# A change to a kernel

A Trainium2 kernel in raw Bass for eight cores. Each change is traced through the code before it is run; then its result is given, and at the end why.

## The inputs

From the reference program:

~~~python
kernel_name = 'mk_seq_postln_d2_jaxref_1024_30f440'
~~~

The reference program's inputs, by name, type and shape, before any split over the cores:

~~~text
L0_attn_x: float32 [8, 2048, 1024]
L0_attn_Wi: float32 [128, 1024]
L0_attn_bi: float32 [128]
L0_attn_Ws: float32 [128, 1024]
L0_attn_bs: float32 [128]
L0_attn_Wo: float32 [1024, 128]
L0_attn_bo: float32 [1024]
L0_attn_A: float32 [128, 128]
L0_attn_B: float32 [128, 128]
L0_attn_C: float32 [128, 128]
L0_ffn_gate_w: float32 [8, 1024]
L0_ffn_gate_b: float32 [8]
L0_ffn_w1: float32 [8, 1024, 4096]
L0_ffn_b1: float32 [8, 4096]
L0_ffn_w2: float32 [8, 4096, 1024]
L0_ffn_b2: float32 [8, 1024]
L1_attn_Wk: float32 [1024, 1024]
L1_attn_Wq: float32 [1024, 1024]
L1_attn_Wv: float32 [1024, 1024]
L1_attn_Wu: float32 [1024, 1024]
L1_attn_kln_w: float32 [64]
L1_attn_kln_b: float32 [64]
L1_attn_qln_w: float32 [64]
L1_attn_qln_b: float32 [64]
L1_ffn_W_r: float32 [1024, 1024]
L1_ffn_W_k: float32 [1024, 1024]
L1_ffn_W_v: float32 [1024, 1024]
L1_ffn_mu_r: float32 [1024]
L1_ffn_mu_k: float32 [1024]
~~~

## The kernel

This version passes the check below. Parts that the changes do not touch are left out, as marked.

~~~python
import numpy as np
import concourse.bass as bass
import concourse.mybir as mybir
from concourse.bass_utils import run_bass_kernel_spmd
F32 = mybir.dt.float32
BF16 = mybir.dt.bfloat16
I32 = mybir.dt.int32
U32 = mybir.dt.uint32
AF = mybir.ActivationFunctionType
ALU = mybir.AluOpType
AX = mybir.AxisListType
T = 2048
D = 1024
NE = 8
HEADS = 16
TS = 512
EPS = 1e-5
HALF = 1024
NHALF = 256
COPIED = [k % 2 == 0 and (k // 2) % 8 != 7 for k in range(NHALF)]
NCOPY = sum(COPIED)
KIND = [[K for K in range(2 * NHALF) if COPIED[K % NHALF] == c] for c in (False, True)]
TURN = {K: i for kind in KIND for i, K in enumerate(kind)}
YW = 2560
BLOB = {}
_o = 0
for _n, _w in (("bi", 1), ("bs", 1), ("b1", 256), ("b2", 64), ("ident", 128), ("iota", 8),
               ("pj", 8), ("gb", 8), ("mur", 8), ("muk", 8), ("qlw", 1), ("qlb", 1),
               ("klw", 1), ("klb", 1), ("gw", 64), ("eps", 1)):
    BLOB[_n] = (_o, _o + _w)
    _o += _w
NBLOB = _o
BBLOB = {"ident": 0, "tri": 128, "ones": 256, "maskA": 384, "maskB": 512, "blk": 640}
def build():
    nc = bass.Bass("TRN2", target_bir_lowering=False)
    def din(name, shape, dtype=F32):
        return nc.dram_tensor(name, list(shape), dtype, kind="ExternalInput").ap()
    def scratch(name, shape, dtype):
        return nc.dram_tensor(name, list(shape), dtype).ap()
# ... lines 40 to 51 left out
    out_d = nc.dram_tensor("out", [T, D], F32, kind="ExternalOutput").ap()
# ... lines 53 to 60 left out
    def place(name, shape, dtype, off):
        per = int(np.prod(shape[1:])) * mybir.dt.size(dtype)
        assert off % 32 == 0 and off + per <= 212832, (name, off, per)
        return nc.alloc_sbuf_tensor_at(name, list(shape), dtype, offset=base + off)[:]
    HT, YT, XE, RG, SM = 0, 65536, 147456, 163840, 188416
    blob = place("blob_s", [128, NBLOB], F32, SM + 16384)
    bblob = place("bblob_s", [128, 768], BF16, SM + 18816)
    def cst(name):
        a, b = BLOB[name]
        return blob[:, a:b]
    def bcst(name):
        return bblob[:, BBLOB[name]:BBLOB[name] + 128]
    identF, identB = cst("ident"), bcst("ident")
    tanh_bf = place("tanh_bf", [128, T], BF16, SM)
    u_bf = place("u_bf", [128, T], BF16, SM + 4096)
# ... lines 76 to 80 left out
    AT = place("AT_s", [128, 128], BF16, SM + 22400)
    BT = place("BT_s", [128, 128], BF16, SM + 22656)
# ... lines 83 to 101 left out
    GT = HT + 49152
    def gtile(name, i, shape):
        return place(name, [128] + shape, F32, GT + 256 * i)
# ... lines 105 to 141 left out
    AO = 163904
# ... lines 143 to 150 left out
    PT = [place("PT%d" % i, [128, 1024], BF16, 196672 + 2048 * i) for i in range(3)]
# ... lines 152 to 159 left out
    x3 = place("x3", [128, 16, D], F32, 32768)
    x3T = place("x3T", [128, 8, 2050], BF16, 98304)
    WkB = place("WkB", [128, 8, D], BF16, 131104)
    WvfB = place("WvfB", [128, 8, D], BF16, 147488)
    x3b = place("x3b", [128, D], BF16, 196672)
    dmx = place("dmx", [128, 8, TS], BF16, AO)
    xr = place("xr", [128, 8, TS], BF16, AO + 8192)
    xk = place("xk", [128, 8, TS], BF16, AO + 16384)
    ka = place("ka", [128, 8, TS], BF16, AO + 24576)
    rg = place("rg", [128, 4, D], BF16, 0)
    zo = [place("zo%d" % i, [128, D], F32, 8192 + 4096 * i) for i in range(2)]
    krl = [place("krl%d" % i, [128, TS], BF16, 196672 + 2048 + 1024 * i) for i in range(2)]
    ps_all = nc.psum_tensor("ps_all", [128, 4096], F32).__enter__()[:]
    ps_bf = ps_all.bitcast(BF16)
    def bank(i, n=1):
        return ps_all[:, i * TS:(i + n) * TS]
    def sem(name):
        return nc.alloc_semaphore(name=name)
    def ge(eng, s, n):
        if n > 0:
            eng.wait_ge(s, n)
    bar = sem("bar")
    def barrier(eng, n):
        eng.drain().then_inc(bar, 1)
        eng.wait_ge(bar, 5 * n)
    def regs_ap(t, ap, reg):
        x = t.lower_ap(ap)
        return mybir.PhysicalAccessPattern(ap=x.ap, offset=x.offset, dtype=x.dtype,
                                           memref=x.memref, memsetref=x.memsetref,
                                           shape_register=reg, bass_ap=x.bass_ap)
    def held(t, out, lhsT, rhs, start, stop, reg=None, shared=False):
        mov = t.lower_ap(rhs) if reg is None else regs_ap(t, rhs, reg)
        dst = t.lower_ap(out) if reg is None else regs_ap(t, out, reg)
        inst = mybir.InstMatmult(
            start_tensor_calc=start, stop_tensor_calc=stop, is_transpose=False,
            is_fmap_onezero=False, is_weight_onezero=False, tile_size=(128, 128),
            tile_position=(0, 0), ldweights=False,
            bass_skip_group_check=shared, name=nc.get_next_instruction_name(),
            engine=mybir.EngineType.PE, ins=[mov, t.lower_ap(lhsT)], outs=[dst])
        return t.add_instruction(inst)
    def set_extents(t, move_cls, n0, n1, one_r):
        slots = [one_r] * 16
        slots[4], slots[12] = n0, n1
        ids = [nc.lookup_reg("%s" % r.name).reg_id for r in slots]
        word = [178, 16] + [0] * 10 + [1, 2, 0, 0, 0, 1] + [0] * 14 + ids + [0] * 16
        uses = [mybir.RegisterAccess(regref=r.name, dtype=mybir.dt.int32) for r in slots]
        t.add_instruction(move_cls(
            name=nc.get_next_instruction_name(), engine=mybir.EngineType.PE,
            ins=[uses[0], uses[4], uses[12]], outs=[], isa_opcode=178, instr=word, verify=True,
            op_name="MoveShape", ant_isa_is_sequencer_only=True, shape_registers=[0, 1],
            dge=False, registers=uses))
    def free_address(eng, ins, value):
        head, last = ins.ins.outs[0].reg_ap_offset.rsplit("_", 1)
        for q in range(int(last) - 6, int(last) + 1):
            try:
                reg = nc.lookup_reg("%s_%d" % (head, q))
            except Exception:
                continue
            if reg.allocated:
                eng.free_register(type(value.val)("%s_%d" % (head, q), eng.engine))
# ... lines 220 to 242 left out
    def slot(K):
        return ring[COPIED[K % NHALF]][TURN[K] % 2]
    def wait_weights(t, K):
        t.wait_ge(wl[COPIED[K % NHALF]][TURN[K] % 2], 16 * (TURN[K] // 2 + 1))
    def wait_slot(eng, K):
        if TURN[K] >= 2:
            E, c = divmod(KIND[COPIED[K % NHALF]][TURN[K] - 2], 32)
            if c < 16:
                eng.wait_ge(hmm, 32 * E + 2 * c + 2)
            else:
                eng.wait_ge(ymm, 16 * E + c - 16 + 1)
    def first_two(P, copied):
        return [K for K in KIND[copied] if K // NHALF == P][:2]
    def cnt3(s, n):
        return (n - s + 2) // 3
    def tensor_program(t):
        def c_chunk(n):
            lo = n * TS
            cb = bank(6 + n % 2)
            t.matmul(cb, BT, u_bf[:, lo:lo + TS], start=True, stop=True)
            if n == 0:
                t.matmul(cb[:, 1:TS], AT, sp_bf[:, 0:TS - 1], start=False,
                         stop=True, skip_group_check=True).then_inc(mmc, 1)
            else:
                t.matmul(cb, AT, sp_bf[:, lo - 1:lo + TS - 1], start=False,
                         stop=True, skip_group_check=True).then_inc(mmc, 1)
        t.wait_ge(wsm, 96)
        for nt in range(4):
            lo = nt * TS
            t.wait_ge(xtl[nt], 16)
            ge(t, evu, nt - 1)
            for dk in range(8):
                mm = t.matmul(bank(nt % 2), WiB[:, dk, :], xTb[:, dk, lo:lo + TS],
                              start=(dk == 0), stop=(dk == 7))
            mm.then_inc(mmu, 1)
            ge(t, evs, nt - 1)
            ge(t, evb, nt - 1)
            for dk in range(8):
                mm = t.matmul(bank(2 + nt % 2), WsB[:, dk, :], xTb[:, dk, lo:lo + TS],
                              start=(dk == 0), stop=(dk == 7))
            mm.then_inc(mms, 1)
# ... lines 284 to 296 left out
        def scan_step(s):
            n = s // TS
            t.wait_ge(act, s)
            t.matmul(bank(6 + n % 2)[:, s % TS:s % TS + 1], AT, tanh_bf[:, s - 1:s],
                     start=False, stop=True, skip_group_check=True).then_inc(spe, 1)
        def route(P):
            t.wait_ge(stt, P + 1)
            for tt in range(8):
                n = 8 * P + tt
                lo = tt * 128
                ge(t, zev, n - 1)
                for j in range(2):
                    mm = t.matmul(bank(2 * (tt % 2) + j), state[P][:, lo:lo + 128],
                                  Mw[:, j * TS:(j + 1) * TS], start=True, stop=True)
                mm.then_inc(atm, 1)
            t.wait_ge(zev, 8 * P + 8)
            def gate_mm(tt):
                t.wait_ge(tev, 8 * P + tt + 1)
                for dk in range(8):
                    mm = t.matmul(bank(4)[:, tt * 8:tt * 8 + 8], x1T[tt % 2][:, dk, :],
                                  cst("gw")[:, dk * 8:dk * 8 + 8],
                                  start=(dk == 0), stop=(dk == 7))
                mm.then_inc(gmm, 1)
# ... lines 320 to 342 left out
        def experts(P):
            step = [HALF]
            def hook(w):
                if P == 0 and w % 4 == 3:
                    scan_step(step[0])
                    step[0] += 1
            def xe_tile(E, j):
                J = 8 * E + j
                t.wait_ge(xg[j % 4], 16 * (J // 4 + 1))
                ge(t, xel, J - 1)
                ps = ps_bf[:, (2 + j % 2) * D:(3 + j % 2) * D]
                for dk in range(8):
                    mm = t.transpose(ps[:, dk * 128:(dk + 1) * 128],
                                     xst[:, j % 4, dk * 128:(dk + 1) * 128], identB)
                mm.then_inc(xtp, 1)
            for j in range(8):
                xe_tile(8 * P, j)
            for e in range(8):
                E = 8 * P + e
# ... lines 362 to 387 left out
                for ob in range(8):
                    ge(t, yev, 2 * (8 * E + ob - 1))
                    y_ps = bank(4 if ob % 2 == 0 else 0, 2)
                    for hb in range(32):
# ... lines 392 to 403 left out
                        w += 1
                        if hb == 19 and e < 7:
                            xe_tile(E + 1, ob)
        def tail(P):
            for j in range(16):
                if j >= 2:
                    t.wait_ge(yca if j % 2 == 0 else ycv, 8 * P + j // 2)
                ps = bank(2 * (j % 2), 2)
                for ob in range(8):
                    mm = t.transpose(ps[:, ob * 128:(ob + 1) * 128],
                                     yT[:, ob, j * 128:(j + 1) * 128], identF)
                mm.then_inc(ttr, 1)
# ... lines 416 to 432 left out
    def scalar_program(a):
        off0, off1 = a.alloc_register("off0"), a.alloc_register("off1")
        a.wait_ge(cl, 32)
        for nt in range(4):
            lo = nt * TS
            a.wait_ge(evs, nt + 1)
            a.activation(sp_bf[:, lo:lo + TS], bank(2 + nt % 2), AF.Identity,
                         bias=cst("bs")).then_inc(evb, 1)
        a.wait_ge(mmM, 1)
        a.activation(Mw, bank(4, 2), AF.Copy).then_inc(evM, 1)
        a.wait_ge(mmc, 2)
        def scan_step(s):
            if s > 0:
                a.wait_ge(spe, s)
            a.activation(tanh_bf[:, s:s + 1], bank(6 + (s // TS) % 2)[:, s % TS:s % TS + 1],
                         AF.Tanh).then_inc(act, 1)
        for s in range(HALF):
            scan_step(s)
        def route(P):
            a.wait_ge(zag, 8 * (P + 1))
            a.activation(lnv, mv[:, :, 1], AF.Ln, bias=cst("eps")).then_inc(lvl, 1)
            a.wait_ge(lvl, P + 1)
            a.activation(rstd, lnv, AF.Exp, scale=-0.5).then_inc(lrs, 1)
# ... lines 456 to 465 left out
        def evict(n, tt):
            a.wait_ge(ttx, n + 1)
            ge(a, gmm, n - 1)
            a.activation(x1T[tt % 2].rearrange("p a b -> p (a b)"), bank(2 * (tt % 2), 2),
                         AF.Copy).then_inc(tev, 1)
        def experts(P):
            step = [HALF]
            def steps(k):
                if P == 0:
                    for _ in range(k):
                        scan_step(step[0])
                        step[0] += 1
            for e in range(8):
                E = 8 * P + e
# ... lines 480 to 486 left out
                for ob in range(8):
                    steps(8)
                    y_ps = bank(4 if ob % 2 == 0 else 0, 2)
                    b2 = cst("b2")[:, e * 8 + ob:e * 8 + ob + 1]
                    a.wait_ge(ymm, 16 * E + 2 * ob + 2)
                    ge(a, yev, 16 * E + 2 * ob)
                    cp = a.activation(yT[:, ob, bass.ds(s0, TS)], y_ps[:, 0:TS], AF.Identity,
                                      bias=b2)
                    cp.then_inc(yev, 1)
                    free_address(a, cp, s0)
                    a.wait_ge(yev, 16 * E + 2 * ob + 1)
                    cp = a.activation(yT[:, ob, bass.ds(s1, TS)], y_ps[:, TS:1024],
                                      AF.Identity, bias=b2)
                    cp.then_inc(yev, 1)
                    free_address(a, cp, s1)
                a.free_register(s0.val)
                a.free_register(s1.val)
        def tail(P):
            for j in range(0, 16, 2):
                J = 16 * P + j
                a.wait_ge(ttr, J + 1)
                ge(a, yst[J % 3], 16 * (J // 3))
                a.activation(ysb[J % 3], bank(0, 2), AF.Copy).then_inc(yca, 1)
        def comb(n):
            b = n % 2 if n >= 8 else 0
            a.wait_ge(cva, n + 1)
            a.activation(lnv[:, 0:1], mv[:, 0, 1:2], AF.Ln, bias=cst("eps")).then_inc(clg, 1)
            a.wait_ge(clg, n + 1)
            a.activation(rstd[:, 0:1], lnv[:, 0:1], AF.Exp, scale=-0.5).then_inc(crs, 1)
            a.wait_ge(cnm, n + 1)
            a.activation(cX1[b], cX1[b], AF.Identity, bias=nmr[:, 0:1],
                         scale=rstd[:, 0:1]).then_inc(cx2, 1)
# ... lines 519 to 535 left out
    def vector_program(v):
        v.memset(bank(4, 2), 0.0).then_inc(pz, 1)
        v.wait_ge(cl, 32)
        for nt in range(4):
            lo = nt * TS
            v.wait_ge(mmu, nt + 1)
            v.tensor_scalar_add(u_bf[:, lo:lo + TS], bank(nt % 2), cst("bi")).then_inc(evu, 1)
            v.wait_ge(mms, nt + 1)
            v.tensor_scalar_add(spf[nt // 2][:, lo % HALF:lo % HALF + TS], bank(2 + nt % 2),
                                cst("bs")).then_inc(evs, 1)
        v.wait_ge(evs, 4)
        def route(P):
# ... lines 548 to 551 left out
            for tt in range(8):
# ... lines 553 to 555 left out
                v.tensor_tensor(z8[:, tt, :], bank(2 * (tt % 2), 2), xt[tt % 2],
                                ALU.add).then_inc(zev, 1)
                v.wait_ge(zev, n + 1)
                v.bn_stats(bnst[:, tt, 0, :], z8[:, tt, 0:TS]).then_inc(zst, 1)
# ... lines 560 to 564 left out
            v.wait_ge(zag, 8 * (P + 1))
            v.scalar_tensor_tensor(nmr, mv[:, :, 0], -1.0, rstd, ALU.mult,
                                   ALU.mult).then_inc(lnm, 1)
            for tt in range(8):
                v.wait_ge(x1r, 8 * P + tt + 1)
                v.tensor_copy(out=x1b[:, tt, :], in_=z8[:, tt, :]).then_inc(x1c, 1)
            k = [28 * P]
            def nxt(ins):
                ins.then_inc(gch, 1)
                k[0] += 1
                v.wait_ge(gch, k[0])
            v.wait_ge(gmm, 8 * (P + 1))
            gb3 = cst("gb").rearrange("p (o e) -> p o e", o=1).to_broadcast([128, 8, 8])
            io3 = cst("iota").rearrange("p (o e) -> p o e", o=1).to_broadcast([128, 8, 8])
            lgp = bank(4)[:, 0:64].rearrange("p (t e) -> p t e", t=8)
            nxt(v.tensor_tensor(lg, lgp, gb3, ALU.add))
            nxt(v.reduce_max(grmx, lg, AX.X))
            nxt(v.tensor_tensor(lg, lg, grmx.to_broadcast([128, 8, 8]), ALU.subtract))
            v.wait_ge(gex, P + 1)
            nxt(v.reduce_sum(gsum, pp, AX.X))
            nxt(v.reciprocal(grec, gsum))
            nxt(v.tensor_tensor(pp, pp, grec.to_broadcast([128, 8, 8]), ALU.mult))
            for tt in range(8):
                v.max(top8[:, tt, :], pp[:, tt, :])
            nxt(v.drain())
            for tt in range(8):
                v.max_index(idx8[:, tt, :], top8[:, tt, :], pp[:, tt, :])
            v.tensor_copy(out=g12[:, P], in_=top8[:, :, 0:2])
            nxt(v.drain())
            nxt(v.tensor_copy(out=idf, in_=idx8[:, :, 0:2]))
            for q in range(2):
                v.tensor_tensor(oh[q], io3, idf[:, :, q:q + 1].to_broadcast([128, 8, 8]),
                                ALU.is_equal)
            nxt(v.drain())
            nxt(v.tensor_tensor(msk, oh[0], oh[1], ALU.add))
            nxt(v.memset(cum[:, 0, :], 0.0))
            v.tensor_copy(out=mskb, in_=msk.rearrange("p t e -> p (t e)"))
            for tt in range(8):
                v.wait_ge(gch, k[0])
                v.tensor_tensor(cum[:, tt + 1, :], cum[:, tt, :], msk[:, tt, :],
                                ALU.add).then_inc(ntr, 1)
                v.wait_ge(ntr, 9 * P + tt + 1)
            v.tensor_copy(out=cumb, in_=cum.rearrange("p t e -> p (t e)"))
            nxt(v.drain())
            v.wait_ge(rmm, P + 1)
            v.tensor_copy(out=rk, in_=bank(5)[:, 0:64].rearrange("p (t e) -> p t e", t=8))
            v.tensor_copy(out=ncnt, in_=bank(5)[:, 64:72])
            nxt(v.drain())
            nxt(v.tensor_tensor_scan(scum, ncnt, ncnt, 0.0, ALU.add, ALU.bypass))
            nxt(v.tensor_sub(sexc, scum, ncnt))
            nxt(v.tensor_scalar(tab2[:, 0, :], ncnt, 0.5, 0.25, ALU.mult, ALU.add))
            nxt(v.tensor_copy(out=half, in_=tab2[:, 0, :]))
            nxt(v.tensor_copy(out=tab2[:, 0, :], in_=half))
# ... lines 618 to 620 left out
            v.tensor_copy(out=tabf[:, 2, :], in_=sexc)
            nxt(v.drain())
            nxt(v.tensor_tensor(tab2[:, 1, :], sexc, tabf[:, 0, :], ALU.add))
            nxt(v.tensor_scalar_min(tabf[:, 3, :], tab2[:, 1, :], 2048.0))
            v.tensor_copy(out=ntab[:, P], in_=tabf)
            nxt(v.tensor_tensor(rkt, rk, sexc.rearrange("p (o e) -> p o e", o=1).to_broadcast(
                [128, 8, 8]), ALU.add))
            for q in range(2):
                v.wait_ge(gch, k[0])
                nxt(v.tensor_tensor(prod, oh[q], rkt, ALU.mult))
                v.reduce_sum(posf[:, q, :], prod, AX.X)
                v.drain()
            pj = cst("pj").rearrange("p (o j) -> p o j", o=1)
            for w in range(2):
                v.tensor_tensor(gixf[:, :, 4 * w:4 * w + 4],
                                pj[:, :, 0:4].to_broadcast([128, 8, 4]),
                                tabf[:, 2 + w, :].rearrange("p (e o) -> p e o", o=1).to_broadcast(
                                    [128, 8, 4]), ALU.add)
            nxt(v.drain())
            nxt(v.tensor_scalar_min(gixf, gixf, 2047.0))
            v.tensor_copy(out=gidx, in_=gixf)
            v.drain().then_inc(x1c, 1)
            v.wait_ge(x1c, 9 * (P + 1))
            v.tensor_copy(out=rpos[:, P], in_=posf.rearrange("p a b -> p (a b)"))
            v.drain().then_inc(gfin, 1)
            v.drain().then_inc(ntr, 1)
        def experts(P):
            def xe_tile(E, j):
                v.wait_ge(xtp, 8 * E + j + 1)
                v.tensor_copy(out=xeT[:, :, j * 128:(j + 1) * 128],
                              in_=ps_bf[:, (2 + j % 2) * D:(3 + j % 2) * D].rearrange(
                                  "p (c q) -> p c q", c=8)).then_inc(xel, 1)
            for j in range(8):
                xe_tile(8 * P, j)
            for e in range(8):
                E = 8 * P + e
                for hb in range(32):
                    v.wait_ge(hmm, 32 * E + hb + 1)
                    v.tensor_scalar(hT[:, hb, :], bank(2 if hb % 2 == 0 else 0, 2),
                                    cst("b1")[:, e * 32 + hb:e * 32 + hb + 1], 0.0,
                                    ALU.add, ALU.max).then_inc(hev, 1)
                if P == 1:
                    comb(e)
# ... lines 664 to 666 left out
        def tail(P):
            for j in range(1, 16, 2):
                J = 16 * P + j
                v.wait_ge(ttr, J + 1)
                ge(v, yst[J % 3], 16 * (J // 3))
                v.tensor_copy(out=ysb[J % 3], in_=bank(2, 2)).then_inc(ycv, 1)
        def comb(n):
# ... lines 674 to 677 left out
            v.wait_ge(gxl[b], 16 * (k + 1))
            v.scalar_tensor_tensor(cX1[b], cY1[b], g12[:, n // 8, i, 0:1], cX1[b], ALU.mult,
                                   ALU.add).then_inc(cz, 1)
            v.wait_ge(cz, 2 * n + 1)
            v.scalar_tensor_tensor(cX1[b], cY2[b], g12[:, n // 8, i, 1:2], cX1[b], ALU.mult,
                                   ALU.add).then_inc(cz, 1)
            v.wait_ge(cz, 2 * n + 2)
            v.bn_stats(bnst[:, 0, 0, :], cX1[b][:, 0:TS]).then_inc(cst_, 1)
# ... lines 686 to 690 left out
            v.wait_ge(cva, n + 1)
            v.scalar_tensor_tensor(nmr[:, 0:1], mv[:, 0, 0:1], -1.0, rstd[:, 0:1], ALU.mult,
                                   ALU.mult).then_inc(cnm, 1)
            v.wait_ge(cx2, n + 1)
            if n >= 8:
# ... lines 696 to 716 left out
    def sync_program(s):
# ... lines 718 to 720 left out
        def load_copy(K):
            wait_slot(s, K)
            i = TURN[K] % NCOPY
            if K < NHALF:
                s.wait_ge(cw[i % 4], 16 * (i // 4 + 1))
            s.dma_start(out=slot(K), in_=wb_d[i]).then_inc(wl[1][TURN[K] % 2], 16)
# ... lines 727 to 739 left out
        def experts(P):
            for e in range(8):
                E = 8 * P + e
                for c in range(32):
                    if c == 8 and P == 1:
                        if e > 0:
                            comb_store(e - 1)
                        comb_load(e)
                    K = 32 * E + c
                    if COPIED[K % NHALF] and K not in first_two(P, True):
                        load_copy(K)
            if P == 1:
                comb_store(7)
        def tail(P):
            for j in range(16):
                J = 16 * P + j
                s.wait_ge(yca if j % 2 == 0 else ycv, 8 * P + j // 2 + 1)
                s.dma_start(out=ys_d[P][j * 128:(j + 1) * 128, :],
                            in_=ysb[J % 3]).then_inc(yst[J % 3], 16)
            for i in range(3):
                s.wait_ge(yst[i], 16 * cnt3(i, 16 * (P + 1)))
        def comb_load(n):
            b = n % 2 if n >= 8 else 0
            k = n if n < 8 else (n - 8) // 2 + (8 if b == 0 else 0)
            ge(s, x2s[b], 16 * k)
            s.dma_start(out=cX1[b], in_=x1_d[n * 128:(n + 1) * 128, :]).then_inc(gxl[b], 16)
        def comb_store(n):
            b = n % 2 if n >= 8 else 0
            s.wait_ge(cx2, n + 1)
            s.wait_ge(cxb, n + 1)
            s.dma_start(out=x2_d[n * 128:(n + 1) * 128, :], in_=cX1[b]).then_inc(x2s[b], 16)
            s.dma_start(out=x2b_d[n * 128:(n + 1) * 128, :], in_=cXb[b]).then_inc(x2bs[b], 16)
# ... lines 772 to 800 left out
    def gpsimd_program(g):
        for dst, src in ((WiB, wi_d), (WsB, ws_d), (AT, at_d), (BT, bt_d), (Cb, c_d),
                         (WoB, wo_d)):
            if dst is WiB or dst is WsB:
                dst = dst.rearrange("p a b -> p (a b)")
            g.dma_start(out=dst, in_=src).then_inc(wsm, 16)
        for nt in range(4):
            g.dma_start(out=xTb[:, :, nt * TS:(nt + 1) * TS],
                        in_=xT_d[:, nt * TS:(nt + 1) * TS].rearrange(
                            "(c p) t -> p c t", p=128)).then_inc(xtl[nt], 16)
        def cast(i):
            if i >= 4:
                g.wait_ge(cw[i % 4], 16 * (i // 4))
            g.dma_start(out=wb_d[i], in_=w_d[KIND[True][i]]).then_inc(cw[i % 4], 16)
        def load_cast(K):
            wait_slot(g, K)
            g.dma_start(out=slot(K), in_=w_d[K % NHALF]).then_inc(wl[0][TURN[K] % 2], 16)
        def route(P):
            g.wait_ge(bol, 16 * (P + 1))
            for tt in range(8):
                n = 8 * P + tt
                g.wait_ge(xld[tt % 2], 16 * (n // 2 + 1))
                g.tensor_tensor(out=xt[tt % 2], in0=xt[tt % 2], in1=bo_bc,
                                op=ALU.add).then_inc(xbo, 1)
            g.wait_ge(gfin, P + 1)
            for tt in range(8):
# ... lines 827 to 833 left out
        def gather(n):
            b = n % 2 if n >= 8 else 0
            ge(g, cz, 2 * n - (2 if n > 8 else 0))
            for q, dst in ((0, cY1[b]), (1, cY2[b])):
                g.indirect_dma_start(
                    out=dst, out_offset=None, in_=ys_d[n // 8][:, :],
                    in_offset=bass.IndirectOffsetOnAxis(
                        ap=rpos[:, n // 8, q * 8 + n % 8:q * 8 + n % 8 + 1],
                        axis=0)).then_inc(gyl[b], 16)
        def rows(E, j):
            P, e = E // 8, E % 8
            J = 8 * E + j
            ge(g, xtp, J - 3)
            g.indirect_dma_start(
                out=xst[:, j % 4, :], out_offset=None, in_=xs_d[P][:, :],
                in_offset=bass.IndirectOffsetOnAxis(ap=gidx[:, e, j:j + 1],
                                                    axis=0)).then_inc(xg[j % 4], 16)
        def experts(P):
            for j in range(8):
                rows(8 * P, j)
            for e in range(8):
                E = 8 * P + e
                for c in range(32):
                    K = 32 * E + c
                    if not COPIED[K % NHALF] and K not in first_two(P, False):
                        load_cast(K)
                    if c == 3 and e < 7:
                        for j in range(4):
                            rows(E + 1, j)
                    if c == 7 and P == 1:
                        gather(e)
                    if c in (23, 25, 27, 29) and e < 7:
                        rows(E + 1, (c - 15) // 2)
        for K in first_two(0, False):
# ... lines 868 to 900 left out
    x3r = sem("x3_ready"); x3t = sem("x3_transposed"); x3ea = sem("x3T_act"); x3ed = sem("x3T_dve")
    dmr = sem("diff_ready"); xrr = sem("xr_ready"); xkr = sem("xk_ready")
    frm = sem("r_mm"); fre = sem("r_ready"); fkm = sem("k_mm"); fkr = sem("k_relu")
    fke = sem("k_ready"); fvm = sem("fv_mm"); fz = sem("z4_gated"); fz2 = sem("z4_made")
    f4s = sem("z4_stats"); f4a = sem("z4_aggr"); f4l = sem("l4_log"); f4r = sem("l4_rstd")
    f4n = sem("l4_nmr"); fo = sem("out_ready"); fst = [sem("fst0"), sem("fst1")]
    AIDX = [(qt, c) for qt in range(16) for c in range(qt // 4 + 1)]
    UNITS = []
# ... lines 909 to 911 left out
    XC = []
    for u_ in UNITS:
        XC.append((XC[-1] if XC else 0) + (2 if u_[2] else 1))
    NX = XC[-1]
    J_END = [max(i for i, u in enumerate(UNITS) if u[0] == j_) for j_ in range(4)]
    def xcount(U):
        return NX * (U // 20) + XC[U % 20]
    def first_slot(m):
        return range(2 * (m - 12), 2 * (m - 11)) if 12 <= m < 32 else range(0)
    def a_bank(h, i):
        return (6 if h % 8 == 0 else 0) + i % 2
    def a_slot(i):
        return range(40 * i // 16, 40 * (i + 1) // 16) if i < 16 else range(0)
    def layer1_tensor(t):
# ... lines 926 to 938 left out
        def var_mm(m):
            t.wait_ge(sqd, m + 1)
            ge(t, rsd, m - 1)
            t.matmul(bank(4 + m % 2), bcst("blk"), sqb[m % 2], start=True,
                     stop=True).then_inc(vvm, 1)
# ... lines 944 to 978 left out
        def a_rows(h):
            t.wait_ge(mcr, h + 1)
            t.transpose(bank(0)[0:16, 0:128], mcol, identF).then_inc(mtr, 1)
        def s_unit(h, i):
            U = 20 * h + i
# ... lines 984 to 1000 left out
        def pv_unit(h, i):
            U = 20 * h + i
# ... lines 1003 to 1018 left out
                t.wait_ge(nrd, 32)
                t.wait_ge(xpd, 8 * NX)
                t.wait_ge(mlr, 8)
            project(hf)
            a_rows(8 * hf)
            for h in range(8 * hf, 8 * hf + 8):
                more = h % 8 != 7
                for i in range(20):
                    s_unit(h, i)
                    if more:
                        for x in a_slot(i):
                            a_chunk(h + 1, x)
                        if i == 17:
                            a_rows(h + 1)
                    if i > 0:
                        pv_unit(h, i - 1)
                pv_unit(h, 19)
        t.wait_ge(wul, 16)
        t.wait_ge(nrd, 64)
        t.wait_ge(xpd, 16 * NX)
        def x3_transpose(tt):
            t.wait_ge(x3r, tt + 1)
            if tt >= 2:
                t.wait_ge(x3ea if tt % 2 == 0 else x3ed, tt // 2)
            ps = bank(4 + 2 * (tt % 2), 2)
            for c in range(8):
                mm = t.transpose(ps[:, c * 128:(c + 1) * 128], x3[:, tt, c * 128:(c + 1) * 128],
                                 identF)
            mm.then_inc(x3t, 1)
        for tt in range(16):
            ge(t, zwd, tt - 1)
            for j in range(2):
                for g in range(8):
                    mm = t.matmul(bank(2 * (tt % 2) + j), aoT[:, g, tt * 128:(tt + 1) * 128],
                                  WuB[:, g, j * TS:(j + 1) * TS],
                                  start=(g == 0), stop=(g == 7))
            mm.then_inc(wum, 1)
            if tt >= 2:
                x3_transpose(tt - 2)
        x3_transpose(14)
        x3_transpose(15)
        t.wait_ge(x3ea, 8)
        t.wait_ge(x3ed, 8)
        t.wait_ge(wrl, 16)
        t.wait_ge(wkl, 16)
        t.wait_ge(wvfl, 16)
        for b in range(4):
            t.wait_ge(xrr, b + 1)
            for i in range(4):
                n = 4 * b + i
                if i < 2:
                    ge(t, fz, 4 * b + i - 1 if b > 0 else 0)
                    ge(t, fz, 4 * b)
                t.wait_ge(zwd, 16)
                ge(t, fre, n - 1)
                for j in range(2):
                    for c in range(8):
                        mm = t.matmul(bank(2 * (i % 2) + j), xr[:, c, i * 128:(i + 1) * 128],
                                      WrB[:, c, j * TS:(j + 1) * TS],
                                      start=(c == 0), stop=(c == 7))
                mm.then_inc(frm, 1)
            t.wait_ge(xkr, b + 1)
            for cp in range(8):
                ge(t, fke, 8 * b + cp - 1)
                for c in range(8):
                    mm = t.matmul(bank(4 + cp % 2), WkB[:, c, cp * 128:(cp + 1) * 128],
                                  xk[:, c, :], start=(c == 0), stop=(c == 7))
                mm.then_inc(fkm, 1)
            t.wait_ge(fke, 8 * (b + 1))
            t.wait_ge(fre, 4 * (b + 1))
            for i in range(4):
                n = 4 * b + i
                ge(t, fz, n - 1)
                for j in range(2):
                    for c in range(8):
                        mm = t.matmul(bank(2 * (i % 2) + j), ka[:, c, i * 128:(i + 1) * 128],
                                      WvfB[:, c, j * TS:(j + 1) * TS],
                                      start=(c == 0), stop=(c == 7))
                mm.then_inc(fvm, 1)
    def layer1_scalar(a):
        for tt in range(0, 16, 2):
            a.wait_ge(vmm, tt + 1)
            a.activation(Vg[:, tt, :, 0:64], bank(0, 2).rearrange("p (h s) -> p h s", s=64),
                         AF.Copy).then_inc(vea, 1)
        def rstd_of(m):
            a.wait_ge(vvm, m + 1)
            a.activation(bank(4 + m % 2), bank(4 + m % 2), AF.Ln,
                         bias=cst("eps")).then_inc(lnd, 1)
            a.wait_ge(lnd, m + 1)
            ge(a, qnr, m - 1)
            a.activation(rsb[m % 2], bank(4 + m % 2), AF.Exp, scale=-0.5).then_inc(rsd, 1)
        def project(hf):
            for m in range(32 * hf, 32 * hf + 32):
                a.wait_ge(pmm, m + 1)
                ge(a, vvm, m - 1)
                a.activation(sqb[m % 2], bank(m % 4), AF.Square).then_inc(sqd, 1)
                if m > 32 * hf:
                    rstd_of(m - 1)
            rstd_of(32 * hf + 31)
        def recip(h, j):
            jj = 4 * h + j
            a.wait_ge(pvd, 20 * h + J_END[j] + 1)
            ge(a, nrd, jj)
            a.activation(rl[0:64, :], bank(6 + jj % 2)[64:128, :], AF.Ln).then_inc(rcl, 1)
            a.wait_ge(rcl, jj + 1)
            a.activation(rl[0:64, :], rl[0:64, :], AF.Exp, scale=-1.0).then_inc(rcd, 1)
        for hf in range(2):
            project(hf)
            for h in range(8 * hf, 8 * hf + 8):
                for i, (j, k0, diag) in enumerate(UNITS):
                    U = 20 * h + i
                    if i == 2 and h % 8 != 0:
                        recip(h - 1, 3)
                    if i - 3 in J_END:
                        recip(h, J_END.index(i - 3))
                    sb = 2 + 2 * (U % 2)
                    a.wait_ge(smm, U + 1)
                    ge(a, pvd, U - 2)
                    if diag:
                        for x in range(2):
                            c0 = (k0 + x - 4 * j) * 128
                            a.activation(PT[U % 3][:, x * TS + c0:(x + 1) * TS],
                                         bank(sb + x)[:, c0:TS], AF.Exp).then_inc(xpd, 1)
                    else:
                        a.activation(PT[U % 3], bank(sb, 2), AF.Exp).then_inc(xpd, 1)
            recip(8 * hf + 7, 3)
        def apply3(tt):
            i = tt % 8
            a.wait_ge(z3a, tt + 1)
            ge(a, l3n, tt - 7)
            a.activation(lnv[:, i:i + 1], mv[:, i, 1:2], AF.Ln, bias=cst("eps")).then_inc(l3l, 1)
            a.wait_ge(l3l, tt + 1)
            a.activation(rstd[:, i:i + 1], lnv[:, i:i + 1], AF.Exp, scale=-0.5).then_inc(l3r, 1)
            a.wait_ge(l3n, tt + 1)
            a.activation(x3[:, tt, :], x3[:, tt, :], AF.Identity, bias=nmr[:, i:i + 1],
                         scale=rstd[:, i:i + 1]).then_inc(x3r, 1)
        def evict3(tt):
            a.wait_ge(x3t, tt + 1)
            a.activation(x3T[:, :, 1 + tt * 128:1 + (tt + 1) * 128],
                         bank(4 + 2 * (tt % 2), 2).rearrange("p (c q) -> p c q", c=8),
                         AF.Copy).then_inc(x3ea, 1)
        for tt in range(16):
            apply3(tt)
            if tt >= 2 and tt % 2 == 0:
                evict3(tt - 2)
        evict3(14)
        def apply4(n):
            i = n % 2
            a.wait_ge(f4a, n + 1)
            a.activation(lnv[:, i:i + 1], mv[:, i, 1:2], AF.Ln, bias=cst("eps")).then_inc(f4l, 1)
            a.wait_ge(f4l, n + 1)
            a.activation(rstd[:, i:i + 1], lnv[:, i:i + 1], AF.Exp, scale=-0.5).then_inc(f4r, 1)
            a.wait_ge(f4n, n + 1)
            a.activation(zo[i], zo[i], AF.Identity, bias=nmr[:, i:i + 1],
                         scale=rstd[:, i:i + 1]).then_inc(fo, 1)
        for b in range(4):
            for i in range(4):
                n = 4 * b + i
                a.wait_ge(frm, n + 1)
                ge(a, fz, n - 3)
                a.activation(rg[:, i, :], bank(2 * (i % 2), 2), AF.Sigmoid).then_inc(fre, 1)
            for cp in range(8):
                a.wait_ge(fkm, 8 * b + cp + 1)
                ge(a, fke, 8 * b + cp - 1)
                a.activation(krl[cp % 2], bank(4 + cp % 2), AF.Relu).then_inc(fkr, 1)
            for i in range(4):
                apply4(4 * b + i)
    def layer1_vector(v):
        v.tensor_scalar_mul(cst("qlw"), cst("qlw"), 0.125).then_inc(qsc, 1)
        v.tensor_scalar_mul(cst("qlb"), cst("qlb"), 0.125).then_inc(qsc, 1)
        v.memset(mch, -3.0e38).then_inc(mcs, 1)
        v.wait_ge(mcs, 1)
        v.wait_ge(qsc, 2)
        for tt in range(1, 16, 2):
            v.wait_ge(vmm, tt + 1)
            v.tensor_copy(out=Vg[:, tt, :, 0:64],
                          in_=bank(2, 2).rearrange("p (h s) -> p h s", s=64)).then_inc(ved, 1)
        def centre(sl):
            p = sl % 2
            w3 = wst[p].rearrange("p a (h s) -> p (a h) s", s=64)
            v.wait_ge(wsl[p], 16 * (sl // 2 + 1))
            ge(v, wcm, sl)
            v.reduce_sum(wsum.rearrange("p (a o) -> p a o", o=1), w3, AX.X).then_inc(wcs, 1)
            v.wait_ge(wcs, sl + 1)
            ge(v, wcd, sl - 1)
            v.tensor_scalar_mul(wmean[sl % 2], wsum, -1.0 / 64).then_inc(wcm, 1)
        def scale(m):
            which = (m // 4) % 2
            v.wait_ge(rsd, m + 1)
            ge(v, qkr, 2 * m - 2)
            v.scalar_tensor_tensor(qtmp[m % 2], bank(m % 4),
                                   cst("qlw" if which == 0 else "klw"), rsb[m % 2],
                                   ALU.mult, ALU.mult).then_inc(qnr, 1)
        def shift(m):
            sl, nt = m // 4, m % 4
            gi, which = (sl // 2) % 4, sl % 2
            dst = (Qh, Kh)[which][gi]
            bb = cst("qlb" if which == 0 else "klb")
            v.wait_ge(qnr, m + 1)
            for x in range(2):
                lo = 64 * x
                v.tensor_scalar_add(dst[x][0:64, nt * TS:(nt + 1) * TS],
                                    qtmp[m % 2][lo:lo + 64, :],
                                    bb[lo:lo + 64, :]).then_inc(qkr, 1)
        def project(hf):
            m0 = 32 * hf
            centre(8 * hf)
            centre(8 * hf + 1)
            for m in range(m0, m0 + 34):
                sl, nt = m // 4, m % 4
                if m < m0 + 32 and nt == 0 and sl % 8 != 0 and sl % 8 != 7:
                    centre(sl + 1)
                for i in first_slot(m - m0):
                    a_max(8 * hf, i)
                if m0 < m <= m0 + 32:
                    scale(m - 1)
                if m >= m0 + 2:
                    shift(m - 2)
        def a_max(h, i):
            qt, c = AIDX[i]
            a = 40 * h + i
            w = (qt % 4 + 1) * 128 if c == qt // 4 else TS
            v.wait_ge(amm, a + 1)
            v.reduce_max(mch[:, qt, c:c + 1], bank(a_bank(h, i))[:, 0:w], AX.X).then_inc(mxd, 1)
        def a_rowmax(h):
            v.wait_ge(mxd, 40 * (h + 1))
            ge(v, mtr, h)
            v.reduce_max(mcol, mch, AX.X).then_inc(mcr, 1)
        def a_rows(h):
            v.wait_ge(mtr, h + 1)
            ge(v, mdl, 32 * h)
            v.tensor_scalar_mul(mhi, bank(0)[0:16, 0:128], -1.0).then_inc(mhr, 1)
            v.wait_ge(mhr, h + 1)
            v.scalar_tensor_tensor(mlo, bank(0)[0:16, 0:128], -1.0, mhi, ALU.mult,
                                   ALU.subtract).then_inc(mlr, 1)
        def normalise(h, j):
            jj = 4 * h + j
            g, hl = h // 2, h % 2
            acc = bank(6 + jj % 2)
            v.wait_ge(pvd, 20 * h + J_END[j] + 1)
            v.wait_ge(rcd, jj + 1)
            v.tensor_tensor(aoT[hl * 64:(hl + 1) * 64, g, j * TS:(j + 1) * TS], acc[0:64, :],
                            rl[0:64, :], ALU.mult).then_inc(nrd, 1)
        for hf in range(2):
            project(hf)
            a_rowmax(8 * hf)
            a_rows(8 * hf)
            for h in range(8 * hf, 8 * hf + 8):
                more = h % 8 != 7
                for i in range(20):
                    if more:
                        for x in a_slot(i):
                            a_max(h + 1, x)
                        if i == 16:
                            a_rowmax(h + 1)
                        if i == 17:
                            a_rows(h + 1)
                    if i == 3 and h % 8 != 0:
                        normalise(h - 1, 3)
                    if i - 4 in J_END:
                        normalise(h, J_END.index(i - 4))
            normalise(8 * hf + 7, 3)
        v.wait_ge(smm, 320)
        v.memset(x3T[:, :, 0:1], 0.0).then_inc(mcs, 1)
        def evict3(tt):
            v.wait_ge(x3t, tt + 1)
            v.tensor_copy(out=x3T[:, :, 1 + tt * 128:1 + (tt + 1) * 128],
                          in_=bank(4 + 2 * (tt % 2), 2).rearrange("p (c q) -> p c q",
                                                                  c=8)).then_inc(x3ed, 1)
        for tt in range(16):
            i = tt % 8
            v.wait_ge(wum, tt + 1)
            v.wait_ge(x2r[tt // 4], 64)
            v.tensor_tensor(x3[:, tt, :], bank(2 * (tt % 2), 2), x3[:, tt, :],
                            ALU.add).then_inc(zwd, 1)
            v.wait_ge(zwd, tt + 1)
            v.bn_stats(bnst[:, i, 0, :], x3[:, tt, 0:TS]).then_inc(z3s, 1)
            v.bn_stats(bnst[:, i, 1, :], x3[:, tt, TS:D]).then_inc(z3s, 1)
            v.wait_ge(z3s, 2 * tt + 2)
            v.bn_aggr(mv[:, i, :], bnst[:, i, :, :]).then_inc(z3a, 1)
            v.wait_ge(z3a, tt + 1)
            v.wait_ge(l3r, tt + 1)
            ge(v, x3r, tt - 7)
            v.scalar_tensor_tensor(nmr[:, i:i + 1], mv[:, i, 0:1], -1.0, rstd[:, i:i + 1],
                                   ALU.mult, ALU.mult).then_inc(l3n, 1)
            if tt >= 3 and tt % 2 == 1:
                evict3(tt - 2)
        evict3(15)
        v.wait_ge(x3ed, 8)
        v.wait_ge(x3ea, 8)
        v.wait_ge(mcs, 2)
        for b in range(4):
            lo = b * TS
            v.wait_ge(dmr, b + 1)
            ge(v, frm, 4 * b)
            for c in range(8):
                op = v.scalar_tensor_tensor(xr[:, c, :], dmx[:, c, :], cst("mur")[:, c:c + 1],
                                            x3T[:, c, lo:lo + TS], ALU.mult, ALU.add)
            v.drain().then_inc(xrr, 1)
            ge(v, fkm, 8 * b)
            for c in range(8):
                op = v.scalar_tensor_tensor(xk[:, c, :], dmx[:, c, :], cst("muk")[:, c:c + 1],
                                            x3T[:, c, lo:lo + TS], ALU.mult, ALU.add)
            v.drain().then_inc(xkr, 1)
            ge(v, fvm, 4 * b)
            for cp in range(8):
                v.wait_ge(fkr, 8 * b + cp + 1)
                v.tensor_tensor(ka[:, cp, :], krl[cp % 2], bank(4 + cp % 2),
                                ALU.mult).then_inc(fke, 1)
            for i in range(4):
                n = 4 * b + i
                k = n % 2
                v.wait_ge(fvm, n + 1)
                v.wait_ge(fre, n + 1)
                ge(v, fst[k], 16 * (n // 2))
                v.tensor_tensor(zo[k], bank(2 * (i % 2), 2), rg[:, i, :],
                                ALU.mult).then_inc(fz, 1)
                v.wait_ge(fz, n + 1)
                v.tensor_tensor(zo[k], zo[k], x3[:, n, :], ALU.add).then_inc(fz2, 1)
                v.wait_ge(fz2, n + 1)
                v.bn_stats(bnst[:, k, 0, :], zo[k][:, 0:TS]).then_inc(f4s, 1)
                v.bn_stats(bnst[:, k, 1, :], zo[k][:, TS:D]).then_inc(f4s, 1)
                v.wait_ge(f4s, 2 * n + 2)
                ge(v, fo, n - 1)
                v.bn_aggr(mv[:, k, :], bnst[:, k, :, :]).then_inc(f4a, 1)
                v.wait_ge(f4a, n + 1)
                v.wait_ge(f4r, n + 1)
                v.scalar_tensor_tensor(nmr[:, k:k + 1], mv[:, k, 0:1], -1.0, rstd[:, k:k + 1],
                                       ALU.mult, ALU.mult).then_inc(f4n, 1)
    def layer1_sync(s):
        for i in range(4):
            s.dma_start_transpose(out=xT2[:, :, i * TS:(i + 1) * TS],
                                  in_=x2b_d[i * TS:(i + 1) * TS, :]).then_inc(x2l[i], 16)
        for sl in range(16):
            ge(s, wcd, sl - 1)
            if sl == 8:
                s.wait_ge(pmm, 32)
            s.dma_start(out=wst[sl % 2].rearrange("p a b -> p (a b)"),
                        in_=wqk_d[sl]).then_inc(wsl[sl % 2], 16)
            if sl in (9, 15):
                for h in range(8 * (sl // 15), 8 * (sl // 15) + 8):
                    gi, hl = (h // 2) % 4, h % 2
                    s.wait_ge(mlr, h + 1)
                    s.wait_ge(one, 17 if h < 8 else 25)
                    s.dma_start(out=Qh[gi][hl][64:65, :], in_=mhi).then_inc(mdl, 16)
                    s.dma_start(out=Qh[gi][hl][65:66, :], in_=mlo).then_inc(mdl, 16)
        s.wait_ge(pvd, 320)
        for tt in range(16):
            s.dma_start(out=x3[:, tt, :],
                        in_=x2_d[tt * 128:(tt + 1) * 128, :]).then_inc(x2r[tt // 4], 16)
        for n in range(16):
            s.wait_ge(fo, n + 1)
            s.dma_start(out=out_d[n * 128:(n + 1) * 128, :], in_=zo[n % 2]).then_inc(fst[n % 2], 16)
        s.wait_ge(fst[0], 128)
        s.wait_ge(fst[1], 128)
    def layer1_gpsimd(g):
        g.dma_start(out=WvB.rearrange("p a b -> p (a b)"), in_=wv_d).then_inc(wvl, 16)
        def centre(sl):
            p = sl % 2
            g.wait_ge(wcm, sl + 1)
            ge(g, pmm, 4 * (sl - 1))
            g.tensor_tensor(
                out=wqkb[p].rearrange("p a (h s) -> p (a h) s", s=64),
                in0=wst[p].rearrange("p a (h s) -> p (a h) s", s=64),
                in1=wmean[p].rearrange("p (a o) -> p a o", o=1).to_broadcast([128, 16, 64]),
                op=ALU.add).then_inc(wcd, 1)
        for i in range(4):
            for h in range(2):
# ... lines 1387 to 1408 left out
        for b in range(4):
            lo = b * TS
            ge(g, xkr, b)
            g.tensor_tensor(out=dmx, in0=x3T[:, :, 1 + lo:1 + lo + TS],
                            in1=x3T[:, :, lo:lo + TS], op=ALU.subtract).then_inc(dmr, 1)
    with nc.Block() as block:
        @block.tensor
        def _(t):
            tensor_program(t)
        @block.scalar
        def _(a):
            scalar_program(a)
        @block.vector
        def _(v):
            vector_program(v)
        @block.sync
        def _(s):
            sync_program(s)
        @block.gpsimd
        def _(g):
            gpsimd_program(g)
    return nc
def _prep_shared(i):
# ... lines 1432 to 1434 left out
    C = np.ascontiguousarray
    def A(k):
        return np.asarray(i[k], f32)
    def rows(w):
        return C(w.reshape(8, 128, -1).transpose(1, 0, 2).reshape(128, -1))
# ... lines 1440 to 1453 left out
    parts = {
# ... lines 1455 to 1460 left out
        "gb": one * A("L0_ffn_gate_b")[None, :],
        "mur": A("L1_ffn_mu_r").reshape(8, 128).T, "muk": A("L1_ffn_mu_k").reshape(8, 128).T,
        "qlw": np.tile(A("L1_attn_qln_w").reshape(64, 1), (2, 1)),
        "qlb": np.tile(A("L1_attn_qln_b").reshape(64, 1), (2, 1)),
        "klw": np.tile(A("L1_attn_kln_w").reshape(64, 1), (2, 1)),
        "klb": np.tile(A("L1_attn_kln_b").reshape(64, 1), (2, 1)),
# ... lines 1467 to 1503 left out
~~~

## The check

Each version is built for the chip and then run in the instruction-level simulator with its race detector on. The run must end, and the outputs must be finite and agree with the reference within bounds. A version can fail by a data race, a semaphore race, a deadlock, NaN or inf, wrong values, a read of memory that it has not written, or a refusal by the build. The simulator fills memory that was never written with NaN and refuses most reads of bytes that still belong to an earlier tile.

## Change 1, to the kernel above

~~~diff
--- before.py
+++ after.py
@@ -1066,9 +1066,6 @@
             t.wait_ge(xrr, b + 1)
             for i in range(4):
                 n = 4 * b + i
-                if i < 2:
-                    ge(t, fz, 4 * b + i - 1 if b > 0 else 0)
-                    ge(t, fz, 4 * b)
                 t.wait_ge(zwd, 16)
                 ge(t, fre, n - 1)
                 for j in range(2):
@@ -1080,18 +1077,19 @@
             t.wait_ge(xkr, b + 1)
             for cp in range(8):
                 ge(t, fke, 8 * b + cp - 1)
+                if cp == 0:
+                    ge(t, fz, 4 * b)
                 for c in range(8):
                     mm = t.matmul(bank(4 + cp % 2), WkB[:, c, cp * 128:(cp + 1) * 128],
                                   xk[:, c, :], start=(c == 0), stop=(c == 7))
                 mm.then_inc(fkm, 1)
             t.wait_ge(fke, 8 * (b + 1))
-            t.wait_ge(fre, 4 * (b + 1))
             for i in range(4):
                 n = 4 * b + i
                 ge(t, fz, n - 1)
                 for j in range(2):
                     for c in range(8):
-                        mm = t.matmul(bank(2 * (i % 2) + j), ka[:, c, i * 128:(i + 1) * 128],
+                        mm = t.matmul(bank(6 - 2 * (i % 2) + j), ka[:, c, i * 128:(i + 1) * 128],
                                       WvfB[:, c, j * TS:(j + 1) * TS],
                                       start=(c == 0), stop=(c == 7))
                 mm.then_inc(fvm, 1)
@@ -1177,12 +1175,14 @@
                 a.wait_ge(frm, n + 1)
                 ge(a, fz, n - 3)
                 a.activation(rg[:, i, :], bank(2 * (i % 2), 2), AF.Sigmoid).then_inc(fre, 1)
+                if b > 0:
+                    apply4(n - 4)
             for cp in range(8):
                 a.wait_ge(fkm, 8 * b + cp + 1)
                 ge(a, fke, 8 * b + cp - 1)
                 a.activation(krl[cp % 2], bank(4 + cp % 2), AF.Relu).then_inc(fkr, 1)
-            for i in range(4):
-                apply4(4 * b + i)
+        for i in range(4):
+            apply4(12 + i)
     def layer1_vector(v):
         v.tensor_scalar_mul(cst("qlw"), cst("qlw"), 0.125).then_inc(qsc, 1)
         v.tensor_scalar_mul(cst("qlb"), cst("qlb"), 0.125).then_inc(qsc, 1)
@@ -1307,31 +1307,35 @@
         v.wait_ge(x3ed, 8)
         v.wait_ge(x3ea, 8)
         v.wait_ge(mcs, 2)
-        for b in range(4):
+        def mix(b):
             lo = b * TS
             v.wait_ge(dmr, b + 1)
             ge(v, frm, 4 * b)
             for c in range(8):
-                op = v.scalar_tensor_tensor(xr[:, c, :], dmx[:, c, :], cst("mur")[:, c:c + 1],
-                                            x3T[:, c, lo:lo + TS], ALU.mult, ALU.add)
+                v.scalar_tensor_tensor(xr[:, c, :], dmx[:, c, :], cst("mur")[:, c:c + 1],
+                                       x3T[:, c, lo:lo + TS], ALU.mult, ALU.add)
             v.drain().then_inc(xrr, 1)
             ge(v, fkm, 8 * b)
             for c in range(8):
-                op = v.scalar_tensor_tensor(xk[:, c, :], dmx[:, c, :], cst("muk")[:, c:c + 1],
-                                            x3T[:, c, lo:lo + TS], ALU.mult, ALU.add)
+                v.scalar_tensor_tensor(xk[:, c, :], dmx[:, c, :], cst("muk")[:, c:c + 1],
+                                       x3T[:, c, lo:lo + TS], ALU.mult, ALU.add)
             v.drain().then_inc(xkr, 1)
+        mix(0)
+        for b in range(4):
             ge(v, fvm, 4 * b)
             for cp in range(8):
                 v.wait_ge(fkr, 8 * b + cp + 1)
                 v.tensor_tensor(ka[:, cp, :], krl[cp % 2], bank(4 + cp % 2),
                                 ALU.mult).then_inc(fke, 1)
+            if b < 3:
+                mix(b + 1)
             for i in range(4):
                 n = 4 * b + i
                 k = n % 2
                 v.wait_ge(fvm, n + 1)
                 v.wait_ge(fre, n + 1)
                 ge(v, fst[k], 16 * (n // 2))
-                v.tensor_tensor(zo[k], bank(2 * (i % 2), 2), rg[:, i, :],
+                v.tensor_tensor(zo[k], bank(6 - 2 * (i % 2), 2), rg[:, i, :],
                                 ALU.mult).then_inc(fz, 1)
                 v.wait_ge(fz, n + 1)
                 v.tensor_tensor(zo[k], zo[k], x3[:, n, :], ALU.add).then_inc(fz2, 1)
~~~

### Trace

1. The hunks in order.
 - Tensor, r loop: `if i < 2: ge(t, fz, ...)` is removed. It touches banks 0-3 and semaphore fz.
 - Tensor, k loop: `if cp == 0: ge(t, fz, 4 * b)` is added (banks 4, 5). The wait `t.wait_ge(fre, 4 * (b + 1))` before the v loop is removed.
 - Tensor, v loop: the output moves from `bank(2 * (i % 2) + j)` to `bank(6 - 2 * (i % 2) + j)`. Even i uses banks 6, 7 and odd i uses banks 4, 5.
 - Scalar: `apply4(n - 4)` is called inside the r loop of block b, after the sigmoid of n, for b > 0. The last four calls come after all blocks. It touches lnv, rstd, zo, f4l, f4r, fo.
 - Vector: the xr/xk work becomes `mix(b)`. mix(0) runs first, and mix(b+1) runs between the ka products of block b and its zo work.
 - Vector: the zo product reads `bank(6 - 2 * (i % 2), 2)`.

2. Can an r product in banks 0-3 overwrite something still needed, now that the fz waits are gone? Before the loop those banks held the wum products, read by the vector add that increments zwd. `t.wait_ge(zwd, 16)` stands before every r product. Within the loop only r products use banks 0-3 now. n=0 and n=1 need nothing more. n=2 has `ge(t, fre, 1)`, so the sigmoid of n=0 has left banks 0, 1. n=6 has fre >= 5, so n=4 is out. n=15 has fre >= 14, so n=13 is out. The wait `ge(t, fre, n - 1)` closes it, and the removed fre wait guarded only the old v placement.

3. Are banks 4-7 ordered between k, v and the transposes? The transposes of x3 ended there, and `t.wait_ge(x3ea, 8)` and `t.wait_ge(x3ed, 8)` cover their readers. For b=0, k uses banks 4, 5, and v n=0 goes to 6, 7. v n=1 goes to 4, 5 after `t.wait_ge(fke, 8 * (b + 1))`, when the vector products, and the relus they follow through fkr, have read them. v n=2 returns to 6, 7 with fz >= 1, and n=3 to 4, 5 with fz >= 2. For b=1, k cp=0 waits fz >= 4, so n=1 and n=3 are out of banks 4, 5. v n=4 also falls after that wait. The writer and the vector reader use the same expression, so placement is consistent. No bank conflict appears.

4. Is `mix(b + 1)` safe where it now stands? mix(1) waits dmr >= 2. The printed end of the gpsimd program waits `ge(g, xkr, b)`, that is xkr >= 1, before rewriting dmx. xkr 1 came from the drain in mix(0), after the vector reads of dmx. xr is rewritten after frm >= 4, and xk after fkm >= 8, both reached by the tensor's block 0 before its v products. mix(1) needs nothing from the scalar's apply4, so vector gets past it.

5. Does ka stay intact? The ka products for b=1 wait fvm >= 4, so all v products of block 0 have read ka. The v products follow fke. That closes.

6. Is rg intact? The sigmoid of n=4 rewrites rg[:, 0, :] after `ge(a, fz, n - 3)`, that is fz >= 1, so the zo product of n=0 has read it. The memory order is right, but this sigmoid also waits `a.wait_ge(frm, n + 1)`, so frm >= 5, and apply4(0) now stands behind both. Can frm 5 be reached before apply4(0) has run? Each engine's stream is followed next.

7. Tensor after k of block 0:
 - v n=0: `ge(t, fz, -1)` emits nothing; the product runs and fvm becomes 1.
 - v n=1: `ge(t, fz, 0)` emits nothing; fvm becomes 2.
 - v n=2: waits fz >= 1.
 - v n=3: waits fz >= 2.
 - Then block 1: `t.wait_ge(xrr, 2)`, and r n=4 raises frm to 5.
 So frm 5 follows, in the tensor's program order, the wait fz >= 2. A wait on that engine's stream holds the matmuls after it: the Trainium skill says matmuls start and complete in program order.

8. Vector after mix(1), i=0:
 - waits fvm >= 1 and fre >= 1, both met (the four sigmoids of block 0 are done); fst wait is for 0.
 - the zo product raises fz to 1; then fz2, the two bn_stats, and `bn_aggr` raises f4a to 1.
 - `v.wait_ge(f4a, n + 1)` passes, then `v.wait_ge(f4r, n + 1)` waits f4r >= 1.
 Only after it comes i=1, whose zo product would raise fz to 2.

9. Scalar after the sigmoids and the eight relus of block 0 goes to b=1, i=0: `a.wait_ge(frm, 5)`, then fz >= 1, the sigmoid, and only then `apply4(n - 4)` = apply4(0). f4r is incremented only by the Exp in apply4, so f4r stays 0 until frm reaches 5.

10. Joining the three: scalar waits for frm 5, held by tensor. Tensor stands at v n=3, needing fz 2, held by vector. Vector stands in n=0 needing f4r 1, held by scalar. fz is at 1, frm at 4, f4r at 0. Could another increment meet any of them? The names are `sem("z4_gated")` and `sem("l4_rstd")`, used only here in the printed lines; frm is raised only by r products. Could v n=3 need just fz 1? `ge(t, fz, n - 1)` with n=3 gives 2, and `ge` emits it since 2 > 0. Could the vector run i=1 before that f4r wait? The wait is in the same loop body, and its queue is in order.

11. In the older order apply4(0) followed the relus of block 0 with no frm 5 in front, so the f4r wait was met. The change removes just that. Sync's stores wait fo >= 1, which apply4(0) never reaches, so they stall also, as do the following mixes.

12. Remaining place: the final `apply4(12 + i)` follows the relus of block 3, and would be reachable only after the stall. Its operands zo[i % 2], lnv and rstd columns are those of the earlier code.

13. Left-out lines: `project`, `s_unit`, `pv_unit`, `a_chunk` and parts of `layer1_gpsimd` are earlier phases. The deciding lines of the last phase are all printed.

14. Weighing: banks, rg, ka, xr, xk and dmx are ordered by the quoted waits, so no race is met before the stall. The three-engine cycle in block 0 holds on every schedule. The forecast is that the run stops with tensor, scalar, vector and sync waiting for ever.

Verdict before the run: it deadlocks (chance of passing: 2 in 100).

### Result

The version deadlocked.

~~~text
DeadlockException: Deadlock detected!
simulate(): machine quiescent with 5 timeline(s) still parked — deadlock:
  Core 0: DVE waits for ACT, ACT waits for PE, PE waits for DVE.
  Core 0: DVE is stuck at I-43417 (EventSemaphore, just before kernel.py:1350): l4_rstd (Sem251) is 0 and must be >= 1. ACT I-38815 (Activation, kernel.py:1168) would add 1, but comes 6 instructions after I-38809, where ACT is stuck; 15 more instructions would add to it.
  Core 0: ACT is stuck at I-38809 (EventSemaphore, just before kernel.py:1177): r_mm (Sem240) is 4 and must be >= 5. PE I-29551 (Matmult, kernel.py:1073) would add 1, but comes 35 instructions after I-29516, where PE is stuck; 11 more instructions would add to it.
  Core 0: PE is stuck at I-29516 (EventSemaphore, just before kernel.py:1092): z4_gated (Sem246) is 1 and must be >= 2. DVE I-43421 (TensorTensor, kernel.py:1338) would add 1, but comes 4 instructions after I-43417, where DVE is stuck; 14 more instructions would add to it.
  Core 0: PL is stuck at I-46178 (EventSemaphore, just before kernel.py:1416): xk_ready (Sem239) is 2 and must be >= 3. DVE I-43499 (Drain, just after kernel.py:1320) would add 1, but comes 82 instructions after I-43417, where DVE is stuck; 1 more instruction would add to it.
  Core 0: SP is stuck at I-44664 (EventSemaphore, just before kernel.py:1375): out_ready (Sem253) is 0 and must be >= 1. ACT I-38817 (Activation, kernel.py:1170) would add 1, but comes 8 instructions after I-38809, where ACT is stuck; 15 more instructions would add to it.
~~~

## Trying a fix

Step 10 found this cycle. The message confirms it: DVE lacks l4_rstd 1, ACT lacks r_mm 5, PE lacks z4_gated 2. A repair must run `apply4(n - 4)` before `a.wait_ge(frm, n + 1)`; this keeps the interleaving and both bank moves. PL and SP only follow.

~~~diff
--- before.py
+++ after.py
@@ -1173,9 +1173,9 @@
             for i in range(4):
                 n = 4 * b + i
+                if b > 0:
+                    apply4(n - 4)
                 a.wait_ge(frm, n + 1)
                 ge(a, fz, n - 3)
                 a.activation(rg[:, i, :], bank(2 * (i % 2), 2), AF.Sigmoid).then_inc(fre, 1)
-                if b > 0:
-                    apply4(n - 4)
             for cp in range(8):
                 a.wait_ge(fkm, 8 * b + cp + 1)
~~~

`apply4(0)` now needs only f4a 1 and f4n 1, so vector reaches n=1 and raises fz to 2; tensor issues v n=3 and then r n=4. Later blocks repeat this. The new risk is a wait in the other direction: fre 1 to 4 precede the first call, and `ge(t, fre, n - 1)` for n=5 needs only the sigmoid of n=3. The rg, zo, mv and rstd waits still cover reuse. A race hidden by the stall is the small remaining risk. Chance of passing: 93 in 100.

The patched version passed the check.

The pass confirms that the cycle is gone and that no hidden race shows; it was not run on a chip. The patch cures the fault and gives up the sigmoid-first order. "A repair must run `apply4(n - 4)` before" is too strong: only the first call of each block has to precede the wait: `apply4(0)` the wait for `frm` 5, `apply4(4)` that for 9 and `apply4(8)` that for 13. Vector could instead run, in each block, the product of i=1 before the `f4r` wait of i=0. "needs only f4a 1 and f4n 1" omits f4l 1, raised by its own Ln.

## Why change 1 failed

The deciding rule, from the code and the message, is that a wait holds everything behind it in its engine's stream. Those waits are in the program itself, so a chip would hang too; the Trainium skill's page on debugging hangs lists unsatisfiable semaphore waits as a cause. The starting kernel ran `apply4` straight after the block's relus, with no wait for the next block's `frm` in front.

The trace in hindsight. Steps 7 to 10 decided it and hold, although step 14 leaves PL out of the engines that stall. The result also supports step 4: the second mix had completed before the stall. Steps 2 and 3 found the banks ordered. The failing run stopped too early to show it, but the patched version keeps both bank moves, the removal of the waits and the new place of `mix(b + 1)`, and passes; no run tested these hunks one by one. Step 11 foresaw the sync stall on `fo`. No deciding step rested on left-out lines or a guess.

To carry over. When work that raises a semaphore is moved behind another wait in the same engine's stream, follow that wait's producer through the other engines and check that none of them needs the moved increment first.
